# A change to a kernel

A Trainium2 kernel in Tile for eight cores. Each change is traced through the code before it is run; then its result is given, and at the end why.

## The inputs

From the reference program:

~~~python
kernel_name = 'mk_adaln_d1_jaxref_r4_3e44fa'
_drawn_inputs = setup_float32
def setup_float32(seed: int=0):
    np.random.seed(seed)
    _w = jnp.asarray
    def _L0_attn_setup():
        import jax, jax.numpy as jnp
        import numpy as np
        DIM = 256
        HEADS = 16
        HEAD_DIM = DIM // HEADS
        ROPE_BASE = 500000.0
        SCALE = HEAD_DIM ** (-0.5)
        def _rope_cos_sin(T, dtype=jnp.float32):
            inv_freq = 1.0 / ROPE_BASE ** (jnp.arange(0, HEAD_DIM, 2, dtype=jnp.float32) / HEAD_DIM)
            t = jnp.arange(T, dtype=jnp.float32)
            freqs = t[:, None] * inv_freq[None, :]
            emb = jnp.concatenate([freqs, freqs], axis=-1)
            return (jnp.cos(emb).astype(dtype), jnp.sin(emb).astype(dtype))
        def _rotate_half(x):
            x1, x2 = jnp.split(x, 2, axis=-1)
            return jnp.concatenate([-x2, x1], axis=-1)
        def _apply_rope(x, cos, sin):
            return x * cos + _rotate_half(x) * sin
        key = jax.random.key(0)
        k1, k2, k3 = jax.random.split(key, 3)
        B, T = (4, 1024)
        x = jax.random.normal(k1, (B, T, DIM), dtype=jnp.float32)
        W_qkv = jax.random.normal(k2, (DIM, 3 * DIM), dtype=jnp.float32) * DIM ** (-0.5)
        W_out = jax.random.normal(k3, (DIM, DIM), dtype=jnp.float32) * DIM ** (-0.5)
        return {'x': x, 'W_qkv': W_qkv, 'W_out': W_out}
    _L0_attn_in = _L0_attn_setup()
    def _L0_ffn_setup():
        import jax, jax.numpy as jnp
        import numpy as np
        E = 8
        K = 2
        CF = 1.25
        key = jax.random.key(0)
        kx, kr, kg, ku, kd = jax.random.split(key, 5)
        D, F = (256, 1024)
        x = jax.random.normal(kx, (4, 512, D), dtype=jnp.float32)
        router_w = 0.02 * jax.random.normal(kr, (E, D), dtype=jnp.float32)
        wg = jax.random.normal(kg, (E, D, F), dtype=jnp.float32) / np.sqrt(D)
        wu = jax.random.normal(ku, (E, D, F), dtype=jnp.float32) / np.sqrt(D)
        wd = jax.random.normal(kd, (E, F, D), dtype=jnp.float32) / np.sqrt(F)
        return {'x': x, 'router_w': router_w, 'wg': wg, 'wu': wu, 'wd': wd}
    _L0_ffn_in = _L0_ffn_setup()
    _L0_c = _w((lambda *s: np.random.randn(*s).astype(np.float32) * 0.05)(2, 256))
    _L0_wmod = _w((lambda *s: np.random.randn(*s).astype(np.float32) * 0.05)(256, 6 * 256) * 256 ** (-0.5))
    _d = {'L0_attn_x': _L0_attn_in['x'], 'L0_attn_W_qkv': _L0_attn_in['W_qkv'], 'L0_attn_W_out': _L0_attn_in['W_out'], 'L0_ffn_router_w': _L0_ffn_in['router_w'], 'L0_ffn_wg': _L0_ffn_in['wg'], 'L0_ffn_wu': _L0_ffn_in['wu'], 'L0_ffn_wd': _L0_ffn_in['wd'], 'L0_c': _L0_c, 'L0_wmod': _L0_wmod}
    _x0 = _d['L0_attn_x']
    _d['L0_attn_x'] = jax.random.normal(jax.random.fold_in(jax.random.key(0), 1), (2, 2048, 256), dtype=_x0.dtype)
    del _x0
    return _d
def setup_float32(seed=0):
    import zlib
    import numpy as np
    out = dict(_drawn_inputs(seed))
    spreads = {}
    factors = {'L0_attn_W_qkv': 7.195, 'L0_attn_W_out': 6.558}
    for name, (base, spread) in spreads.items():
        noise = np.random.default_rng([zlib.crc32(name.encode()), seed]).standard_normal(out[name].shape)
        drawn = base * np.exp(spread * noise) if base else spread * noise
        out[name] = jnp.asarray(drawn.astype(out[name].dtype))
    for name, factor in factors.items():
        out[name] = (out[name] * factor).astype(out[name].dtype)
    return out
def setup_inputs():
    return {k: jnp.asarray(v).astype(jnp.bfloat16) for k, v in setup_float32(0).items()}
~~~

## The kernel

This version passes the check below.

~~~python
import numpy as np
import ml_dtypes
import concourse.bass as bass
from concourse import mybir
from concourse.libnrt import CoreAddress, get_dma_mask_from_physical, logical_to_physical_core_id
BF = mybir.dt.bfloat16
F32 = mybir.dt.float32
U32 = mybir.dt.uint32
I32 = mybir.dt.int32
I16 = mybir.dt.int16
AF = mybir.ActivationFunctionType
ALU = mybir.AluOpType
AX = mybir.AxisListType
G8 = [list(range(8))]
CORES = ("core_a", "core_b", "hbm")
CAP = 640
NTH = 16
NPASS = 5
BIG = 1024.0
TILE_ORDER = "slots are in tile order: a later chunk has no row of an exchanged tile, or the repair runs"
INC0 = 3 * 16 + 4 * 8
def input_shard_spec():
    return {
        "L0_attn_x": ("core_a", ("core_b", "hbm"), None),
        "L0_c": ("core_a", None),
        "L0_ffn_wg": (CORES, None, None),
        "L0_ffn_wu": (CORES, None, None),
        "L0_ffn_wd": (CORES, None, None),
    }
def _const_bf():
    p = np.arange(128)
    ident = np.eye(128)
    upper = (p[:, None] < p[None, :]).astype(np.float64)
    ones = np.ones((128, 128))
    blk = (p[:, None] // 16 == p[None, :] // 16).astype(np.float64)
    iota = np.broadcast_to(p[None, :], (128, 128))
    return np.concatenate([ident, upper, ones, blk, iota], 1).astype(ml_dtypes.bfloat16)
def _const_f32():
    p = np.arange(128)
    ident = np.eye(128)
    prow = p[:, None].astype(np.float64)
    thr = np.broadcast_to(np.arange(1, NTH + 1)[None, :], (128, NTH))
    i8 = np.broadcast_to(np.arange(8)[None, :], (128, 8))
    i5 = np.broadcast_to(np.arange(5)[None, :], (128, 5))
    c1 = np.broadcast_to((np.arange(8)[None, :] * 4 + np.arange(4)[:, None] + 1).reshape(1, 32), (128, 32))
    lim = np.broadcast_to(np.repeat([0, 0, 0, 4096], 8)[None, :], (128, 32))
    return np.concatenate([ident, prow, thr, i8, i5, c1, lim], 1).astype(np.float32)
def _const_core():
    inv = (1.0 / 500000.0 ** (np.arange(0, 16, 2, dtype=np.float32) / np.float32(16))).astype(np.float32)
    t = np.arange(2048, dtype=np.float32)
    fr = t[:, None] * inv[None, :]
    emb = np.concatenate([fr, fr], 1).astype(np.float32)
    cos, sin = np.cos(emb), np.sin(emb).copy()
    sin[:, :8] *= -1.0
    bf, f = [], []
    for r in range(8):
        b = (r % 4) * 512
        c, s = cos[b:b + 512], sin[b:b + 512]
        ctok = c.reshape(4, 128, 16).transpose(1, 0, 2).reshape(128, 64)
        stok = s.reshape(4, 128, 16).transpose(1, 0, 2).reshape(128, 64)
        cT = np.tile(c.T, (8, 1)) * 0.25
        sT = np.tile(s.T, (8, 1)) * 0.25
        bf.append(np.concatenate([ctok, stok, cT, sT], 1))
        f.append(np.broadcast_to((np.arange(8) // 4 == r // 4).astype(np.float32)[None], (128, 8)))
    return np.concatenate(bf, 0).astype(ml_dtypes.bfloat16), np.concatenate(f, 0).astype(np.float32)
def kernel(tc, ins, outs):
    nc = tc.nc
    V, S, P, T = nc.vector, nc.scalar, nc.gpsimd, nc.tensor
    out = outs[0]
    cbf_d = nc.inline_tensor(_const_bf(), "cbf")
    cf_d = nc.inline_tensor(_const_f32(), "cf32")
    kb, kf = _const_core()
    ccb_d = nc.inline_tensor(kb, "ccb")
    ccf_d = nc.inline_tensor(kf, "ccf")
    hall = nc.dram_tensor("hall", [4096, 256], BF)
    part = nc.dram_tensor("part", [4096, 256], BF)
    pool_cm = tc.sbuf_pool(name="sb", bufs=1)
    ps_cm = tc.psum_pool(name="ps", bufs=8)
    with pool_cm as sb, ps_cm as ps:
        def st(shape, dt, name, bufs=None):
            return sb.tile(shape, dt, name=name) if bufs is None else sb.tile(shape, dt, name=name, bufs=bufs)
        def bank(dt=F32, n=512):
            return ps.tile([128, n], dt, tag="bk", name="bk")
        x = st([128, 4, 256], BF, "x")
        nc.sync.dma_start(out=x[:], in_=ins["L0_attn_x"][0].rearrange("(t p) d -> p t d", p=128))
        cT = st([128, 2], BF, "cT")
        nc.scalar.dma_start(out=cT[:], in_=ins["L0_c"][0].rearrange("(k p) -> p k", p=128))
        S.preload_act_table_set("natural_log_exp_and_others")
        wmod = st([128, 2, 1536], BF, "wmod")
        wmod_v = ins["L0_wmod"].rearrange("(k p) n -> p k n", p=128)
        nc.sync.dma_start(out=wmod[:, :, 0:512], in_=wmod_v[:, :, 0:512])
        cbf = st([128, 640], BF, "cbf_s")
        nc.sync.dma_start(out=cbf[:], in_=cbf_d[:, :])
        wqkv = st([128, 2, 768], BF, "wqkv")
        wqkv_v = ins["L0_attn_W_qkv"].rearrange("(k p) n -> p k n", p=128)
        nc.sync.dma_start(out=wqkv[:, :, 256:768], in_=wqkv_v[:, :, 256:768])
        nc.sync.dma_start(out=wqkv[:, :, 0:256], in_=wqkv_v[:, :, 0:256])
        pid = nc.sync.partition_id()
        ccb = st([128, 1152], BF, "ccb_s")
        nc.sync.dma_start(out=ccb[:], in_=ccb_d[bass.ds(pid * 128, 128), :])
        ccf = st([128, 8], F32, "ccf_s")
        nc.sync.dma_start(out=ccf[:], in_=ccf_d[bass.ds(pid * 128, 128), :])
        cf = st([128, 222], F32, "cf_s")
        nc.sync.dma_start(out=cf[:], in_=cf_d[:, :])
        nc.sync.dma_start(out=wmod[:, :, 512:1536], in_=wmod_v[:, :, 512:1536])
        wo = st([128, 2, 256], BF, "wo")
        nc.sync.dma_start(out=wo[:], in_=ins["L0_attn_W_out"].rearrange("(k p) n -> p k n", p=128))
        rw = st([8, 256], BF, "rw")
        nc.sync.dma_start(out=rw[:], in_=ins["L0_ffn_router_w"][:, :])
        wg = st([128, 2, 1024], BF, "wg")
        nc.sync.dma_start(out=wg[:], in_=ins["L0_ffn_wg"][0].rearrange("(k p) n -> p k n", p=128))
        wu = st([128, 2, 1024], BF, "wu")
        nc.sync.dma_start(out=wu[:], in_=ins["L0_ffn_wu"][0].rearrange("(k p) n -> p k n", p=128))
        wd = st([128, 8, 256], BF, "wd")
        nc.sync.dma_start(out=wd[:], in_=ins["L0_ffn_wd"][0].rearrange("(k p) n -> p k n", p=128))
        ident, upper, ones, blk, iota = (cbf[:, i * 128:(i + 1) * 128] for i in range(5))
        identf = cf[:, 0:128]
        prow = cf[:, 128:129]
        thr_m = cf[:, 129:145]
        i8 = cf[:, 145:153]
        i5 = cf[:, 153:158]
        c1 = cf[:, 158:190]
        lim = cf[:, 190:222]
        cosk = ccb[:, 0:64].rearrange("p (t d) -> p t d", t=4)
        sink = ccb[:, 64:128].rearrange("p (t d) -> p t d", t=4)
        cosq = ccb[:, 128:640]
        sinq = ccb[:, 640:1152]
        order = tc.manual_schedule(engines={mybir.EngineType.PE, mybir.EngineType.Activation, mybir.EngineType.DVE})
        order.__enter__()
        pidv = nc.vector.snap(nc.vector.partition_id() & 4)
        wz = st([128, 512], BF, "wz")
        V.memset(wz[:], 0.0)
        def warm(n, src=None):
            pw = bank()
            for _ in range(n):
                T.matmul(pw[:], wz[:, 0:128], wz[:] if src is None else src, start=True, stop=True)
        warm(10)
        epsb = st([128, 1], F32, "epsb")
        V.memset(epsb[:], 1e-5)
        tiny = st([128, 1], F32, "tiny")
        V.memset(tiny[:], 1e-37)
        th = st([128, 2], F32, "th")
        stt1 = st([128, 4, 6], F32, "stt1")
        mv1 = st([128, 4, 2], F32, "mv1")
        rs1 = st([128, 4], F32, "rs1")
        xn = st([128, 4, 256], BF, "xn")
        def stats1(t):
            V.bn_stats(stt1[:, t, :], x[:, t, :])
            V.bn_aggr(mv1[:, t, :], stt1[:, t, :])
        def rstd1(h):
            hs = slice(2 * h, 2 * h + 2)
            S.activation(rs1[:, hs], mv1[:, hs, 1], AF.Ln, bias=epsb[:])
            S.activation(rs1[:, hs], rs1[:, hs], AF.Exp, scale=-0.5)
        V.tensor_scalar(th[:], cT[:], -1.0, 80.0, op0=ALU.mult, op1=ALU.min)
        S.activation(th[:], th[:], AF.Exp)
        S.activation(th[:], th[:], AF.Ln, bias=1.0)
        S.activation(th[:], th[:], AF.Exp, scale=-1.0)
        stats1(0)
        stats1(1)
        rstd1(0)
        sil = st([128, 2], F32, "sil")
        hl = st([128, 2, 2], BF, "hl")
        V.tensor_tensor(sil[:], th[:], cT[:], op=ALU.mult)
        V.bn_stats(stt1[:, 2, :], x[:, 2, :])
        V.tensor_copy(hl[:, :, 0], sil[:])
        V.bn_aggr(mv1[:, 2, :], stt1[:, 2, :])
        V.tensor_tensor(hl[:, :, 1], sil[:], hl[:, :, 0], op=ALU.subtract)
        stats1(3)
        rstd1(1)
        srep = st([128, 4, 128], BF, "srep")
        P.tensor_copy(srep[:], hl[:].rearrange("p k h -> p (k h)").unsqueeze(2).to_broadcast([128, 4, 128]))
        def mod_T(mT, cols):
            for i, c in enumerate(cols):
                for k in range(2):
                    for h in range(2):
                        T.matmul(mT[:, i:i + 1], wmod[:, k, c:c + 128], hl[:, k, h:h + 1], start=(k + h == 0), stop=(k + h == 2))
        mT = bank()
        mod_T(mT, (0, 128, 256, 384))
        modc = st([128, 8], F32, "modc")
        for t in range(2):
            V.tensor_scalar(xn[:, t, :], x[:, t, :], mv1[:, t, 0:1], rs1[:, t:t + 1], op0=ALU.subtract, op1=ALU.mult)
        V.tensor_copy(modc[:, 0:2], mT[:, 0:2])
        V.tensor_scalar(modc[:, 2:4], mT[:, 2:4], 1.0, None, op0=ALU.add)
        for t in range(2, 4):
            V.tensor_scalar(xn[:, t, :], x[:, t, :], mv1[:, t, 0:1], rs1[:, t:t + 1], op0=ALU.subtract, op1=ALU.mult)
        hT = st([128, 2, 512], BF, "hT")
        for hf in range(2):
            pt = [bank(BF, 1024), bank(BF, 1024)]
            cs = slice(hf * 256, hf * 256 + 256)
            for k in range(2):
                for u in range(2):
                    T.transpose(pt[k][:, u * 128:(u + 1) * 128], xn[:, 2 * hf + u, k * 128:(k + 1) * 128], ident)
            V.tensor_scalar(hT[:, 0, cs], pt[0][:, 0:256], modc[:, 2:3], modc[:, 0:1], op0=ALU.mult, op1=ALU.add)
            S.activation(hT[:, 1, cs], pt[1][:, 0:256], AF.Identity, scale=modc[:, 3:4], bias=modc[:, 1:2])
        wqs = st([128, 2, 256], BF, "wqs")
        w3 = wqkv[:, :, 0:256].rearrange("p k (h d) -> p k h d", d=16)
        o3 = wqs[:].rearrange("p k (h d) -> p k h d", d=16)
        P.tensor_copy(o3[:, :, :, 0:8], w3[:, :, :, 8:16])
        P.tensor_copy(o3[:, :, :, 8:16], w3[:, :, :, 0:8])
        ksb = st([128, 4, 256], BF, "ksb")
        vsb = st([128, 4, 2, 132], BF, "vsb")
        P.memset(vsb[:, :, :, 128:129], 1.0)
        pks = []
        for t in range(4):
            pk = bank()
            for k in range(2):
                T.matmul(pk[:], hT[:, k, t * 128:(t + 1) * 128], wqkv[:, k, 256:768], start=(k == 0), stop=(k == 1))
            pks.append(pk)
        vv = [pk[:, 256:512].rearrange("p (g c) -> p g c", g=2) for pk in pks]
        S.copy(ksb[:, 0, :], pks[0][:, 0:256])
        V.tensor_copy(vsb[:, 0, :, 0:128], vv[0])
        S.copy(ksb[:, 1, :], pks[1][:, 0:256])
        S.copy(vsb[:, 1, :, 0:128], vv[1])
        for t in (2, 3):
            S.copy(ksb[:, t, :], pks[t][:, 0:256])
        for t in (2, 3):
            S.copy(vsb[:, t, :, 0:128], vv[t])
        qf = st([128, 2, 512], BF, "qf")
        qa = st([128, 2, 512], BF, "qa")
        qb = st([128, 2, 512], BF, "qb")
        qt = st([128, 2, 512], BF, "qt")
        pqs = []
        for g in range(2):
            pr = bank()
            for k in range(2):
                T.matmul(pr[:], wqs[:, k, g * 128:(g + 1) * 128], hT[:, k, :], start=(k == 0), stop=(k == 1))
            pq = bank()
            for k in range(2):
                T.matmul(pq[:], wqkv[:, k, g * 128:(g + 1) * 128], hT[:, k, :], start=(k == 0), stop=(k == 1))
            pqs.append((pq, pr))
        mT2 = bank()
        mod_T(mT2, (768, 896, 1024, 1152))
        pg = bank()
        for i, c in enumerate((512, 1280)):
            n = 0
            for k in range(2):
                for h in range(2):
                    T.matmul(pg[:, i * 256:(i + 1) * 256], srep[:, k * 2 + h, :], wmod[:, k, c:c + 256], start=(n == 0), stop=(n == 3))
                    n += 1
        kt1 = st([128, 4, 256], BF, "kt1")
        kt2 = st([128, 4, 256], BF, "kt2")
        kft = st([128, 4, 256], BF, "kft")
        def krope(u):
            us = slice(2 * u, 2 * u + 2)
            k4 = ksb[:, us, :].rearrange("p t (h d) -> p t h d", d=16)
            a4 = kt1[:, us, :].rearrange("p t (h d) -> p t h d", d=16)
            b4 = kt2[:, us, :].rearrange("p t (h d) -> p t h d", d=16)
            V.tensor_tensor(b4[:, :, :, 0:8], k4[:, :, :, 8:16], sink[:, us, 0:8].unsqueeze(2).to_broadcast([128, 2, 16, 8]), op=ALU.mult)
            V.tensor_tensor(b4[:, :, :, 8:16], k4[:, :, :, 0:8], sink[:, us, 8:16].unsqueeze(2).to_broadcast([128, 2, 16, 8]), op=ALU.mult)
            V.tensor_tensor(a4, k4, cosk[:, us, :].unsqueeze(2).to_broadcast([128, 2, 16, 16]), op=ALU.mult)
            V.tensor_tensor(kt1[:, us, :], kt1[:, us, :], kt2[:, us, :], op=ALU.add)
            V.tensor_scalar(kt2[:, us, :], kt1[:, us, :], 0.0, None, op0=ALU.min)
        def kexp(u):
            us = slice(2 * u, 2 * u + 2)
            S.activation(kt2[:, us, :], kt2[:, us, :], AF.Exp)
        def kmax(u):
            us = slice(2 * u, 2 * u + 2)
            V.tensor_scalar(kt1[:, us, :], kt1[:, us, :], 0.0, None, op0=ALU.max)
        def kfeat(u):
            us = slice(2 * u, 2 * u + 2)
            V.tensor_tensor(kft[:, us, :], kt1[:, us, :], kt2[:, us, :], op=ALU.add)
        krope(0)
        kexp(0)
        krope(1)
        S.copy(qb[:, 0, :], pqs[0][1][:])
        kexp(1)
        kmax(0)
        kmax(1)
        kfeat(0)
        kfeat(1)
        S.copy(qa[:, 0, :], pqs[0][0][:])
        S.copy(qb[:, 1, :], pqs[1][1][:])
        S.copy(qa[:, 1, :], pqs[1][0][:])
        V.tensor_tensor(qa[:, 0, :], qa[:, 0, :], cosq, op=ALU.mult)
        for g in range(2):
            P.tensor_tensor(qb[:, g, :], qb[:, g, :], sinq, op=ALU.mult)
        kvc = st([128, 2, 17], F32, "kvc")
        kvm = st([128, 2, 128], F32, "kvm")
        pvs = [bank(), bank()]
        for t in range(4):
            for g in range(2):
                T.matmul(pvs[g][:, 0:129], kft[:, t, g * 128:(g + 1) * 128], vsb[:, t, g, 0:129], start=(t == 0), stop=(t == 3))
        pm = bank()
        for i, c in enumerate((768, 1024)):
            for k in range(2):
                T.matmul(pm[:, i * 256:(i + 1) * 256], srep[:, k * 2, :], wmod[:, k, c:c + 256], start=(k == 0), stop=(k == 1))
        for g in range(2):
            V.tensor_tensor(kvm[:, g, :], pvs[g][:, 0:128], blk, op=ALU.mult)
            S.copy(kvc[:, g, 16:17], pvs[g][:, 128:129])
        V.tensor_reduce(kvc[:, :, 0:16], kvm[:].rearrange("p g (h v) -> p g v h", v=16), axis=AX.X, op=ALU.add)
        kvr = st([128, 8, 34], F32, "kvr")
        with tc.collective(replica_groups=G8, shared_outs=[kvr[:]], sems=1, stream="kv") as cc:
            inc = cc.remote_dma_broadcast_einops(kvr[:], kvc[:].rearrange("p g f -> p (g f)"), remote_sem=cc.sems[0], repeat="R p f -> S p R f")
            cc.wait_inc(cc.sems[0], inc, acquire=[kvr[:]])
        pgs = st([128, 512], F32, "pgs")
        gab = st([128, 512], F32, "gab")
        S.activation(pgs[:], pg[:], AF.Sign, bias=tiny[:])
        S.activation(gab[:], pg[:], AF.Abs)
        V.tensor_tensor(qa[:, 1, :], qa[:, 1, :], cosq, op=ALU.mult)
        for g in range(2):
            V.tensor_tensor(qa[:, g, :], qa[:, g, :], qb[:, g, :], op=ALU.add)
            V.tensor_scalar(qt[:, g, :], qa[:, g, :], 0.0, None, op0=ALU.min)
            S.activation(qt[:, g, :], qt[:, g, :], AF.Exp)
        V.scalar_tensor_tensor(gab[:, 0:256], gab[:, 0:256], 0.25, pgs[:, 0:256], op0=ALU.max, op1=ALU.mult)
        wog = st([128, 2, 256], BF, "wog")
        P.tensor_tensor(wog[:], wo[:], gab[:, 0:256].unsqueeze(1).to_broadcast([128, 2, 256]), op=ALU.mult)
        kvs = st([128, 2, 17], F32, "kvs")
        V.tensor_reduce(kvs[:].rearrange("p g f -> p (g f)"), kvr[:, bass.ds(pidv, 4), :].rearrange("p r f -> p f r"), axis=AX.X, op=ALU.add)
        warm(4, qt[:, 0, :])
        warm(2, qt[:, 1, :])
        for g in range(2):
            V.tensor_scalar(qa[:, g, :], qa[:, g, :], 0.0, None, op0=ALU.max)
        V.tensor_tensor(qf[:, 0, :], qa[:, 0, :], qt[:, 0, :], op=ALU.add)
        bdk = st([128, 2, 128], BF, "bdk")
        bds = st([128, 2, 8], BF, "bds")
        V.tensor_tensor(bds[:], kvs[:, :, 16:17].to_broadcast([128, 2, 8]), blk[:, 0:128:16].unsqueeze(1).to_broadcast([128, 2, 8]), op=ALU.mult)
        V.tensor_tensor(qf[:, 1, :], qa[:, 1, :], qt[:, 1, :], op=ALU.add)
        for g in range(2):
            V.tensor_tensor(bdk[:, g, :].rearrange("p (h v) -> p h v", v=16), kvs[:, g, 0:16].unsqueeze(1).to_broadcast([128, 8, 16]),
                            blk.rearrange("p (h v) -> p h v", v=16), op=ALU.mult)
        warm(2, qf[:, 0, :])
        S.copy(modc[:, 4:6], mT2[:, 0:2])
        S.activation(modc[:, 6:8], mT2[:, 2:4], AF.Identity, bias=1.0)
        rT = st([128, 2, 8], BF, "rT")
        rTs = st([128, 2, 8], BF, "rTs")
        pr_ = bank(BF, 1024)
        for k in range(2):
            T.transpose(pr_[:, k * 8:(k + 1) * 8], rw[:, k * 128:(k + 1) * 128], ident[0:8, 0:8])
        S.copy(rT[:], pr_[:, 0:16].rearrange("p (k e) -> p k e", k=2))
        for k in range(2):
            S.mul(rTs[:, k, :], pr_[:, k * 8:(k + 1) * 8], modc[:, 6 + k:7 + k])
        sbr = st([128, 2, 128], BF, "sbr")
        P.tensor_copy(sbr[:], modc[:, 4:6].unsqueeze(2).to_broadcast([128, 2, 128]))
        sbbc = st([128, 256], BF, "sbbc")
        cbbc = st([128, 256], BF, "cbbc")
        sbbc0 = st([128, 1], F32, "sbbc0")
        S.copy(sbbc[:], pm[:, 0:256])
        S.activation(cbbc[:], pm[:, 256:512], AF.Identity, bias=1.0)
        S.copy(sbbc0[:], pm[:, 0:1])
        P.tensor_scalar(gab[:, 256:512], gab[:, 256:512], 0.25, None, op0=ALU.max)
        P.tensor_tensor(gab[:, 256:512], gab[:, 256:512], pgs[:, 256:512], op=ALU.mult)
        zt = st([128, 8, 256], BF, "zt")
        P.memset(zt[:, 1:8, :], 0.0)
        P.memset(zt[:, 0, 8:256], 0.0)
        P.tensor_scalar(zt[:, 0, 0:8], kvr[:, :, 0], 0.0, None, op0=ALU.mult)
        part_z = part[:, :].rearrange("(j p a) d -> j p a d", p=128, a=8)
        for j in range(4):
            nc.sync.dma_start(out=part_z[j], in_=zt[:])
        pas = []
        def pa(t):
            return pas[t][:, 0:256]
        pd = bank()
        for t in range(4):
            for g in range(2):
                T.matmul(pd[:, t * 16 + g * 8:t * 16 + g * 8 + 8], qf[:, g, t * 128:(t + 1) * 128], bds[:, g, :], start=True, stop=True)
        pns = [bank(), bank()]
        def pn(t):
            return pns[t // 2][:, (t % 2) * 256:(t % 2) * 256 + 256]
        for t in range(4):
            for g in range(2):
                T.matmul(pn(t)[:, g * 128:(g + 1) * 128], qf[:, g, t * 128:(t + 1) * 128], bdk[:, g, :], start=True, stop=True)
        rden = st([128, 64], F32, "rden")
        V.tensor_scalar(rden[:], pd[:, 0:64], 1e-6, None, op0=ALU.max)
        V.reciprocal(rden[:], rden[:])
        warm(1)
        o_ = st([128, 4, 256], BF, "o_")
        oT = st([128, 4, 2, 128], BF, "oT")
        x1 = st([128, 4, 256], F32, "x1")
        stt2 = st([128, 4, 6], F32, "stt2")
        mv2 = st([128, 4, 2], F32, "mv2")
        rs2 = st([128, 4], F32, "rs2")
        h2n = st([128, 4, 256], BF, "h2n")
        h2b = st([128, 4, 256], BF, "h2b")
        h2T = st([128, 4, 2, 128], BF, "h2T")
        for t in range(4):
            V.tensor_tensor(o_[:, t, :].rearrange("p (h v) -> p h v", v=16), pn(t).rearrange("p (h v) -> p h v", v=16),
                            rden[:, t * 16:(t + 1) * 16].unsqueeze(2).to_broadcast([128, 16, 16]), op=ALU.mult)
        def oTr(t):
            pt = bank(BF, 1024)
            for g in range(2):
                T.transpose(pt[:, g * 128:(g + 1) * 128], o_[:, t, g * 128:(g + 1) * 128], ident)
            S.copy(oT[:, t].rearrange("p g c -> p (g c)"), pt[:, 0:256])
        def wout(t):
            pas.append(bank())
            T.matmul(pa(t), ident, x[:, t, :], start=True, stop=False)
            for g in range(2):
                T.matmul(pa(t), oT[:, t, g, :], wog[:, g, :], start=False, stop=(g == 1))
        oTr(0)
        oTr(1)
        wout(0)
        oTr(2)
        wout(1)
        oTr(3)
        wout(2)
        wout(3)
        pbr = bank()
        for k in range(2):
            T.matmul(pbr[:, 0:8], sbr[:, k, :], rT[:, k, :], start=(k == 0), stop=(k == 1))
        tie = st([128, 8], F32, "tie")
        brs = st([128, 8], F32, "brs")
        P.tensor_scalar(tie[:], i8, -1e-6, None, op0=ALU.mult)
        def stats2(t):
            V.bn_stats(stt2[:, t, :], pa(t))
            V.bn_aggr(mv2[:, t, :], stt2[:, t, :])
        def rstd2(h):
            hs = slice(2 * h, 2 * h + 2)
            S.activation(rs2[:, hs], mv2[:, hs, 1], AF.Ln, bias=epsb[:])
            S.activation(rs2[:, hs], rs2[:, hs], AF.Exp, scale=-0.5)
        def norm2(t):
            V.tensor_scalar(h2n[:, t, :], x1[:, t, :], mv2[:, t, 0:1], rs2[:, t:t + 1], op0=ALU.subtract, op1=ALU.mult)
        pl = bank()
        def router(t):
            pt = bank(BF, 1024)
            for k in range(2):
                T.transpose(pt[:, k * 128:(k + 1) * 128], h2n[:, t, k * 128:(k + 1) * 128], ident)
            return pt
        def logits(t):
            for k in range(2):
                T.matmul(pl[:, t * 8:(t + 1) * 8], h2T[:, t, k, :], rTs[:, k, :], start=(k == 0), stop=(k == 1))
        def hcopy(t, pt):
            S.copy(h2T[:, t].rearrange("p k c -> p (k c)"), pt[:, 0:256])
        stats2(0)
        S.copy(x1[:, 0, :], pa(0))
        stats2(1)
        S.copy(x1[:, 1, :], pa(1))
        rstd2(0)
        stats2(2)
        S.copy(x1[:, 2, :], pa(2))
        norm2(0)
        stats2(3)
        S.copy(x1[:, 3, :], pa(3))
        rstd2(1)
        norm2(1)
        S.copy(brs[:], pbr[:, 0:8])
        P.tensor_tensor(tie[:], tie[:], brs[:], op=ALU.add)
        pt0 = router(0)
        hcopy(0, pt0)
        pt1 = router(1)
        norm2(2)
        hcopy(1, pt1)
        pt2 = router(2)
        norm2(3)
        hcopy(2, pt2)
        logits(0)
        pt3 = router(3)
        logits(1)
        logits(2)
        V.tensor_copy(h2T[:, 3].rearrange("p k c -> p (k c)"), pt3[:, 0:256])
        logits(3)
        lg = st([128, 4, 8], F32, "lg")
        V.tensor_tensor(lg[:], pl[:, 0:32].rearrange("p (t e) -> p t e", t=4), tie[:].unsqueeze(1).to_broadcast([128, 4, 8]), op=ALU.add)
        mx = st([128, 4, 8], F32, "mx")
        for t in range(4):
            V.max(mx[:, t, :], lg[:, t, :])
        ex = st([128, 4, 8], F32, "ex")
        V.tensor_tensor(ex[:], lg[:], mx[:, :, 0:1].to_broadcast([128, 4, 8]), op=ALU.subtract)
        S.activation(ex[:], ex[:], AF.Exp)
        msk = st([128, 4, 8], F32, "msk")
        V.tensor_tensor(msk[:], lg[:], mx[:, :, 1:2].to_broadcast([128, 4, 8]), op=ALU.is_ge)
        V.tensor_tensor(msk[:], msk[:], ex[:], op=ALU.mult)
        den = st([128, 4], F32, "den")
        V.tensor_reduce(den[:], ex[:], axis=AX.X, op=ALU.add)
        p12 = st([128, 4], F32, "p12")
        V.tensor_reduce(p12[:], msk[:], axis=AX.X, op=ALU.add)
        V.scalar_tensor_tensor(den[:], den[:], 1e-6, p12[:], op0=ALU.mult, op1=ALU.add)
        V.reciprocal(den[:], den[:])
        wsel = st([128, 8, 4], F32, "wsel")
        V.tensor_tensor(wsel[:].rearrange("p e t -> p t e"), msk[:], den[:].unsqueeze(2).to_broadcast([128, 4, 8]), op=ALU.mult)
        w_r = st([128, 8, 4], F32, "w_r")
        with tc.collective(replica_groups=G8, shared_outs=[w_r[:]], sems=1, stream="w") as cc:
            inc = cc.remote_dma_broadcast_einops(w_r[:], wsel[:], remote_sem=cc.sems[0], rearrange="R p S f -> S p R f")
            cc.wait_inc(cc.sems[0], inc, acquire=[w_r[:]])
        order.__exit__(None, None, None)
        iotax = st([128, 128, 32], BF, "iotax")
        z0 = st([128, 1], F32, "z0")
        P.tensor_scalar(z0[:], w_r[:, 0, 0:1], 0.0, None, op0=ALU.mult)
        for cq in range(4):
            S.activation(iotax[:, :, cq * 8:cq * 8 + 8], iota.unsqueeze(2).to_broadcast([128, 128, 8]), AF.Identity, bias=z0[:])
        ev = st([128, 4, 8, 256], BF, "ev")
        i5x = st([128, 5, 32], BF, "i5x")
        P.tensor_copy(i5x[:], i5.unsqueeze(2).to_broadcast([128, 5, 32]))
        scn = st([128, 65], F32, "scn")
        zer = st([128, 64], F32, "zer")
        P.memset(zer[:], 0.0)
        P.memset(scn[:, 0:1], 0.0)
        P.tensor_tensor(h2b[:], h2n[:], cbbc[:].unsqueeze(1).to_broadcast([128, 4, 256]), op=ALU.mult)
        P.tensor_tensor(h2b[:, :, 1:256], h2b[:, :, 1:256], sbbc[:, 1:256].unsqueeze(1).to_broadcast([128, 4, 255]), op=ALU.add)
        sb0 = st([128, 1], F32, "sb0")
        P.tensor_scalar(sb0[:], w_r[:, 0, 0:1], 0.0, sbbc0[:], op0=ALU.mult, op1=ALU.add)
        P.tensor_scalar(h2b[:, :, 0], h2b[:, :, 0], sb0[:], None, op0=ALU.add)
        with tc.collective(replica_groups=G8, shared_outs=[hall[:, :]], sems=1, stream="h") as cc:
            inc = cc.remote_dma_broadcast_einops(hall[:, :], h2b[:], remote_sem=cc.sems[0], repeat="R p t d -> S (R t p) d")
            cc.wait_inc(cc.sems[0], inc, acquire=[hall[:, :]])
        wf = w_r[:].rearrange("p r t -> p (r t)")
        base = st([128, 4, 32], BF, "base")
        P.tensor_scalar(base[:, 0, :], prow.to_broadcast([128, 32]), -128.0, None, op0=ALU.add)
        P.tensor_copy(base[:, 1, :], c1)
        wt = w_r[:].rearrange("p r t -> p t r")
        b4 = base[:].rearrange("p a (t r) -> p a t r", t=4)
        V.tensor_copy(b4[:, 2], wt)
        V.tensor_tensor(b4[:, 3], wt, b4[:, 2], op=ALU.subtract)
        thr = st([128, NTH], F32, "thr", 2)
        lo = st([128, 1], F32, "lo", 2)
        V.memset(lo[:], 1e-30)
        step = 1.0 / NTH
        V.tensor_scalar(thr[:], thr_m, step, None, op0=ALU.mult)
        wb = wf.unsqueeze(2).to_broadcast([128, 32, NTH])
        for i in range(NPASS):
            cmp_ = st([128, 32, NTH], BF, "cmp", 2)
            pc = bank()
            for eng, j0, j1 in ((V, 0, 20), (V, 20, 32)):
                eng.tensor_tensor(cmp_[:, j0:j1, :], wb[:, j0:j1, :], thr[:].unsqueeze(1).to_broadcast([128, j1 - j0, NTH]), op=ALU.is_ge)
            for j in range(8):
                T.matmul(pc[:, 0:4 * NTH], ones, cmp_[:, 4 * j:4 * j + 4, :].rearrange("p a b -> p (a b)"), start=(j == 0), stop=(j == 7))
            last = i == NPASS - 1
            prep = st([128, NTH], F32, "prep", 2)
            if last:
                V.tensor_scalar(prep[:, 0:1], lo[:], step, None, op0=ALU.add)
            else:
                V.tensor_scalar(prep[:], thr_m, step / NTH, lo[:], op0=ALU.mult, op1=ALU.add)
            cnt = st([128, NTH], F32, "cnt", 2)
            V.tensor_reduce(cnt[:], pc[:, 0:4 * NTH].rearrange("p (a b) -> p b a", b=NTH), axis=AX.X, op=ALU.add)
            kj = st([128, NTH], F32, "kj", 2)
            kk = st([128, 1], F32, "kk", 2)
            V.tensor_scalar(kj[:], cnt[:], float(CAP) + 0.5, 0.0, op0=ALU.is_gt, op1=ALU.add, accum_out=kk[:])
            lo_n = st([128, 1], F32, "lo", 2)
            if last:
                hi_ = st([128, 1], F32, "hi_")
                V.scalar_tensor_tensor(hi_[:], kk[:], step, prep[:, 0:1], op0=ALU.mult, op1=ALU.add)
                V.scalar_tensor_tensor(lo_n[:], kk[:], step, lo[:], op0=ALU.mult, op1=ALU.add)
            else:
                thr = st([128, NTH], F32, "thr", 2)
                V.scalar_tensor_tensor(thr[:], kk[:].to_broadcast([128, NTH]), step, prep[:], op0=ALU.mult, op1=ALU.add)
                V.scalar_tensor_tensor(lo_n[:], kk[:], step, lo[:], op0=ALU.mult, op1=ALU.add)
                step /= NTH
            lo = lo_n
        gb16 = st([128, 2, 32], BF, "gb16")
        g4 = gb16[:].rearrange("p a (t r) -> p a t r", t=4)
        V.tensor_scalar(g4[:, 0], wt, hi_[:], None, op0=ALU.is_ge)
        V.scalar_tensor_tensor(g4[:, 1], wt, lo[:], g4[:, 0], op0=ALU.is_ge, op1=ALU.subtract)
        gflat = gb16[:].rearrange("p a c -> p (a c)")
        pp2 = bank()
        T.matmul(pp2[:, 0:64], ones, gflat, start=True, stop=True)
        pp = bank()
        T.matmul(pp[:, 0:64], upper, gflat, start=True, stop=True)
        V.tensor_tensor_scan(scn[:, 1:65], pp2[:, 0:64], zer[:], 0.0, op0=ALU.add, op1=ALU.add)
        ab = st([128, 2, 32], F32, "ab")
        V.scalar_tensor_tensor(ab[:].rearrange("p a c -> p (a c)"), scn[:, 0:64], -BIG, pp[:, 0:64], op0=ALU.add, op1=ALU.add)
        V.tensor_tensor(ab[:], ab[:], gb16[:], op=ALU.mult)
        order2 = tc.manual_schedule(engines={mybir.EngineType.PE, mybir.EngineType.DVE})
        order2.__enter__()
        posi = st([128, 3, 32], I16, "posi")
        V.scalar_tensor_tensor(posi[:, 0, :], ab[:, 0, :], BIG, ab[:, 1, :], op0=ALU.add, op1=ALU.add)
        V.tensor_scalar(posi[:, 2, :], posi[:, 0, :], 7, None, op0=ALU.logical_shift_right)
        V.tensor_scalar(posi[:, 1, :], posi[:, 0, :], 127, None, op0=ALU.bitwise_and)
        A = st([128, 128, 32], BF, "A")
        oh5 = st([128, 5, 32], BF, "oh5")
        pay = st([128, 4, 5, 32], BF, "pay")
        pi = bank()
        def build(eng, q):
            cs = slice(q * 8, q * 8 + 8)
            eng.tensor_tensor(A[:, :, cs], iotax[:, :, cs], posi[:, 1, cs].unsqueeze(1).to_broadcast([128, 128, 8]), op=ALU.is_equal)
        V.tensor_tensor(oh5[:], i5x[:], posi[:, 2, :].unsqueeze(1).to_broadcast([128, 5, 32]), op=ALU.is_equal)
        V.tensor_tensor(pay[:], oh5[:].unsqueeze(1).to_broadcast([128, 4, 5, 32]), base[:].unsqueeze(2).to_broadcast([128, 4, 5, 32]), op=ALU.mult)
        build(V, 0)
        build(V, 1)
        build(V, 2)
        build(V, 3)
        for c in range(32):
            T.matmul(pi[:, 0:20], A[:, :, c], pay[:, :, :, c].rearrange("p a b -> p (a b)"), start=(c == 0), stop=(c == 31))
        inv = st([128, 4, 5], F32, "inv")
        V.tensor_copy(inv[:, 0, :], pi[:, 0:5])
        idg = st([128, 5], I32, "idg")
        V.scalar_tensor_tensor(idg[:], pi[:, 5:10], 128.0, inv[:, 0, :], op0=ALU.mult, op1=ALU.add)
        V.tensor_copy(inv[:, 1:4, :], pi[:, 5:20].rearrange("p (a b) -> p a b", b=5))
        gidx = idg[:].bitcast(U32)
        wsl = st([128, 5], F32, "wsl")
        V.tensor_tensor(wsl[:], inv[:, 2, :], inv[:, 3, :], op=ALU.add)
        emp = st([128, 5], F32, "emp")
        V.tensor_scalar(emp[:], inv[:, 1, :], 0.5, 8192.0, op0=ALU.is_lt, op1=ALU.mult)
        ids = st([128, 5], I32, "ids")
        idf = st([128, 5], F32, "idf")
        V.scalar_tensor_tensor(idf[:], inv[:, 1, :], 128.0, inv[:, 0, :], op0=ALU.mult, op1=ALU.add)
        V.tensor_tensor(ids[:], idf[:], emp[:], op=ALU.add)
        sidx = ids[:].bitcast(U32)
        late = st([128, 2, 32], F32, "late")
        late_n = st([128, 1], F32, "late_n")
        late_r = st([128, 8], F32, "late_r")
        late_t = st([128, 1], F32, "late_t")
        late_s = st([128, 1], BF, "late_s")
        flag = st([128, 1], I32, "flag")
        V.tensor_tensor(late[:, 0, :], posi[:, 0, :], lim, op=ALU.is_ge)
        V.scalar_tensor_tensor(late[:, 1, :], posi[:, 0, :], float(CAP), late[:, 0, :], op0=ALU.is_lt, op1=ALU.mult)
        V.tensor_reduce(late_n[:], late[:, 1, :], axis=AX.X, op=ALU.add)
        order2.__exit__(None, None, None)
        hg = [st([128, 256], BF, f"hg{c}") for c in range(5)]
        for c in range(5):
            P.indirect_dma_start(out=hg[c][:], out_offset=None, in_=hall[:, :],
                                 in_offset=bass.IndirectOffsetOnAxis(ap=gidx[:, c:c + 1], axis=0),
                                 bounds_check=4095, oob_is_err=False)
        hgT = st([128, 2, 640], BF, "hgT")
        act = st([128, 8, 640], BF, "act")
        yo = [st([128, 256], BF, f"yo{c}") for c in range(5)]
        acc = st([128, 4, 8, 256], BF, "acc")
        sg = [st([128, 256], F32, f"sg{i}") for i in range(4)]
        nsg = [0]
        scat = []
        early = []
        def load_T(c):
            pt = bank(BF, 1024)
            for k in range(2):
                T.transpose(pt[:, k * 128:(k + 1) * 128], hg[c][:, k * 128:(k + 1) * 128], ident)
            V.tensor_copy(hgT[:, :, c * 128:(c + 1) * 128], pt[:, 0:256].rearrange("p (k s) -> p k s", k=2))
        def gate_up(f, c0, c1_):
            a, b = c0 * 128, c1_ * 128
            p12_ = bank() if b - a <= 256 else None
            n = b - a
            for h, w in enumerate((wg, wu)):
                for k in range(2):
                    T.matmul(p12_[:, h * 256:h * 256 + n], w[:, k, f * 128:(f + 1) * 128], hgT[:, k, a:b], start=(k == 0), stop=(k == 1))
            s_ = sg[nsg[0] % 4]
            nsg[0] += 1
            S.activation(s_[:, 0:n], p12_[:, 0:n], AF.Silu)
            V.tensor_tensor(act[:, f, a:b], s_[:, 0:n], p12_[:, 256:256 + n], op=ALU.mult)
        def down(c):
            py = bank()
            for f in range(8):
                T.matmul(py[:, 0:256], act[:, f, c * 128:(c + 1) * 128], wd[:, f, :], start=(f == 0), stop=(f == 7))
            V.tensor_scalar(yo[c][:], py[:, 0:256], wsl[:, c:c + 1], None, op0=ALU.mult)
            si = P.indirect_dma_start(out=part[:, :], out_offset=bass.IndirectOffsetOnAxis(ap=sidx[:, c:c + 1], axis=0),
                                      in_=yo[c][:], in_offset=None, bounds_check=4095, oob_is_err=False)
            for o in scat:
                tc.declare_no_dep(si.ins, o.ins, reason="each expert slot holds a different token row")
            for o in early:
                tc.declare_no_dep(si.ins, o.ins, reason=TILE_ORDER)
            scat.append(si)
        ev_free = [acc[:], ev[:]]
        part_v = part[:, :].rearrange("(s t p) d -> s t p d", t=4, p=128)
        out_v = out.rearrange("b s d -> (b s) d").rearrange("(r t p) d -> t p r d", t=4, p=128)
        y = st([128, 4, 256], BF, "y")
        one = st([128, 1], F32, "one")
        between = st([128, 1], F32, "between")
        rgate = st([128, 256], F32, "rgate")
        x1g = st([128, 4, 256], F32, "x1g")
        with tc.collective(replica_groups=G8, shared_outs=ev_free + [late_r[:]], sems=11, stream="c") as cc:
            def exchange(t):
                inc = cc.remote_dma_broadcast_einops(acc[:, t], part_v[:, t], remote_sem=cc.sems[t], rearrange="R S p d -> S p R d", local_sem=cc.sems[9])
                cc.wait_inc(cc.sems[t], inc, acquire=[acc[:, t]])
                for o in scat[t + 2:]:
                    tc.declare_no_dep(cc.last_trigger.ins, o.ins, reason=TILE_ORDER)
                early.append(cc.last_trigger)
            pcs = {}
            def residual(t):
                pcs[t] = bank()
                T.matmul(pcs[t][:, 0:256], identf, x1g[:, t, :], start=True, stop=False)
            def combine(t):
                for r in range(8):
                    T.matmul(pcs[t][:, 0:256], ident, acc[:, t, r, :], start=False, stop=(r == 7))
                V.tensor_tensor(y[:, t, :], pcs[t][:, 0:256], gab[:, 256:512], op=ALU.mult)
            def peer(arm):
                rank = arm.logical % 8
                me = logical_to_physical_core_id(arm.logical, arm.node_id_4)
                root = logical_to_physical_core_id(arm.logical - rank, arm.node_id_4)
                return rank, CoreAddress.from_physical(root), get_dma_mask_from_physical(me, root)
            def send(t, rank, dst, mask):
                cc.remote_dma(ev[:, t, rank, :], y[:, t, :], remote_sem=cc.sems[4 + t], pid=dst.pnc, routing_id=dst.rid,
                              dma_engine_mask=mask, local_sem=cc.sems[8])
            def store(tiles, last):
                for arm in tc.SwitchCoreId([mybir.EngineType.Pool, mybir.EngineType.SP], n=128):
                    rank, dst, mask = peer(arm)
                    if rank == 0:
                        cc.wait_entry_barrier(synchronizes=[])
                        for t in tiles:
                            cc.wait_inc(cc.sems[4 + t], INC0, acquire=[ev[:, t, 1:8, :]])
                            nc.sync.dma_start(out=out_v[t, :, 0, :], in_=y[:, t, :])
                            nc.sync.dma_start(out=out_v[t, :, 1:8, :], in_=ev[:, t, 1:8, :])
                    else:
                        for t in tiles:
                            send(t, rank, dst, mask)
                        if last:
                            cc.wait_inc(cc.sems[8], 4 * bin(mask).count("1"), acquire_for_writing=[y[:]], block_collective=True)
            order3 = tc.manual_schedule(engines={mybir.EngineType.PE, mybir.EngineType.DVE, mybir.EngineType.Activation, mybir.EngineType.Pool})
            order3.__enter__()
            inc = cc.remote_dma_broadcast_einops(late_r[:].unsqueeze(2), late_n[:], remote_sem=cc.sems[10], repeat="R p f -> S p R f", local_sem=cc.sems[9])
            cc.wait_inc(cc.sems[10], inc, acquire=[late_r[:]])
            warm(8)
            load_T(0)
            warm(1)
            for f in range(8):
                gate_up(f, 0, 1)
                if f == 3:
                    load_T(1)
                if f == 5:
                    load_T(2)
                    V.tensor_scalar(one[:], hgT[:, 0, 0:1], 0.0, 1.0, op0=ALU.mult, op1=ALU.add)
                if f == 7:
                    V.tensor_scalar(rgate[:], gab[:, 256:512], one[:], None, op0=ALU.mult)
                    V.reciprocal(rgate[:], rgate[:])
                    P.tensor_tensor(x1g[:], x1[:], rgate[:].unsqueeze(1).to_broadcast([128, 4, 256]), op=ALU.mult)
            for f in range(8):
                gate_up(f, 1, 3)
                if f == 2:
                    load_T(3)
                if f == 4:
                    load_T(4)
            down(0)
            for f in range(8):
                if f == 4:
                    V.tensor_reduce(late_t[:], late_r[:], axis=AX.X, op=ALU.add)
                    V.tensor_copy(late_s[:], late_t[:])
                if f == 6:
                    pl_ = bank()
                    T.matmul(pl_[:, 0:1], ones, late_s[:], start=True, stop=True)
                    V.tensor_copy(flag[:], pl_[:, 0:1])
                gate_up(f, 3, 5)
                if f == 0:
                    down(1)
                    exchange(0)
                if f == 2:
                    down(2)
            exchange(1)
            down(3)
            down(4)
            residual(0)
            combine(0)
            P.memset(between[:], 0.0)
            exchange(2)
            store((0,), False)
            exchange(3)
            residual(1)
            warm(3)
            combine(1)
            residual(2)
            residual(3)
            warm(4)
            combine(2)
            combine(3)
            order3.__exit__(None, None, None)
            store((1, 2, 3), True)
            cc.wait_inc(cc.sems[9], 5 * nc.gpsimd.remote_dma_broadcast_local_sem_inc, acquire_for_writing=[part[:, :], late_n[:]], block_collective=True)
        redo = nc.values_load(flag[0:1, 0:1], engines=[mybir.EngineType.Pool, mybir.EngineType.SP, mybir.EngineType.PE, mybir.EngineType.DVE], min_val=0, max_val=1 << 20)
        with tc.If(redo > 0):
            with tc.collective(replica_groups=G8, shared_outs=[acc[:], ev[:]], sems=6, stream="r") as cr:
                for t in range(3):
                    inc = cr.remote_dma_broadcast_einops(acc[:, t], part_v[:, t], remote_sem=cr.sems[t], rearrange="R S p d -> S p R d")
                    cr.wait_inc(cr.sems[t], inc, acquire=[acc[:, t]])
                for t in range(3):
                    residual(t)
                    combine(t)
                    inc = cr.remote_dma_broadcast_einops(ev[:, t], y[:, t, :], remote_sem=cr.sems[3 + t], repeat="R p d -> S p R d")
                    cr.wait_inc(cr.sems[3 + t], inc, acquire=[ev[:, t]])
                    nc.sync.dma_start(out=out_v[t], in_=ev[:, t])
~~~

## The check

Each version is built for the chip and then run in the instruction-level simulator with its race detector on. The run must end, and the outputs must be finite and agree with the reference within bounds. A version can fail by a data race, a semaphore race, a deadlock, NaN or inf, wrong values, a read of memory that it has not written, or a refusal by the build. The simulator fills memory that was never written with NaN and refuses most reads of bytes that still belong to an earlier tile. Tile gives a tile its slot at its first write; tiles of one tag take their slots in the order in which the code first writes them, while other ready work may be reordered; a deadlock over slots is found when the kernel is built. The race detector takes semaphore waits and drains, with what follows from them, as order. Queue order serves between TensorE's matmuls and transposes, except in the row-tile case below; on another engine it does not order a compute instruction's write after an earlier compute instruction's read, whatever the distance. It also counts as data races, when nothing orders them, two engines on one PSUM bank and 32-partition quadrant, reads included; two matmuls from different row tiles of one tiling mode into one bank and quadrant; and two Pool instructions in which different Q7 cores both read or both write the same 16 partitions, the cores being counted from each operand's start partition. A wait on an engine's compute instruction covers its earlier compute instructions. Most reads of SBUF or PSUM bytes last written under another tensor's name are refused, padding included.

## Change 1, to the kernel above

~~~diff
--- before.py
+++ after.py
@@ -42,7 +42,7 @@
     thr = np.broadcast_to(np.arange(1, NTH + 1)[None, :], (128, NTH))
     i8 = np.broadcast_to(np.arange(8)[None, :], (128, 8))
     i5 = np.broadcast_to(np.arange(5)[None, :], (128, 5))
-    c1 = np.broadcast_to((np.arange(8)[None, :] * 4 + np.arange(4)[:, None] + 1).reshape(1, 32), (128, 32))
+    c1 = np.broadcast_to((np.arange(8)[None, :] * 4 + np.arange(4)[::-1][:, None] + 1).reshape(1, 32), (128, 32))
     lim = np.broadcast_to(np.repeat([0, 0, 0, 4096], 8)[None, :], (128, 32))
     return np.concatenate([ident, prow, thr, i8, i5, c1, lim], 1).astype(np.float32)
 def _const_core():
@@ -495,7 +495,7 @@
         base = st([128, 4, 32], BF, "base")
         P.tensor_scalar(base[:, 0, :], prow.to_broadcast([128, 32]), -128.0, None, op0=ALU.add)
         P.tensor_copy(base[:, 1, :], c1)
-        wt = w_r[:].rearrange("p r t -> p t r")
+        wt = w_r[:].rearrange("p r t -> p t r")[:, ::-1, :]
         b4 = base[:].rearrange("p a (t r) -> p a t r", t=4)
         V.tensor_copy(b4[:, 2], wt)
         V.tensor_tensor(b4[:, 3], wt, b4[:, 2], op=ALU.subtract)
~~~

### Trace

1. Hunk 1 reverses the tile index in the host constant `c1`: column `t'*8 + r` now holds `r*4 + (3-t') + 1`. It is read through `cf[:, 158:190]` into `base[:, 1, :]`. Hunk 2 reverses the middle axis of the view `wt` of `w_r`, shape `[128, 4, 8]`. It is read into `base[:, 2]`, `base[:, 3]` and both halves of `gb16`. No tag, bank, semaphore or shape changes.

2. Is the reversed view a legal operand? Dim 0 is still the partition. The later dims become step -1 over 4 and step 4 over 8, from offset 3. VectorE reads it in a copy, a subtract and two compares, on fp32 at 4-byte-aligned addresses. The Trainium skill's VectorE page names step -1 among the steps its fast mode accepts, so negative steps exist in hardware. How slicing treats `::-1` at build time is not printed; nothing shown refuses it.

3. Do token ids still match their weights? Column `t'=0, r=0` has weight `w_r[p,0,3]` and `c1 = 4`. The id is `4*128 + (p-128) = 384+p`, which is tile 3 of rank 0. Column `t'=3, r=7` has `w_r[p,7,0]` and `c1 = 29`, giving `29*128-128+p = 3584+p`, tile 0 of rank 7. Values 1..32 are exact in bf16. Gather, scatter and weight agree. The threshold search reads `wf`, which is unreversed, and only counts.

4. Which slots do the tiles take now? `tensor_tensor_scan` runs over columns in `t'` order, so tile 3 comes first and tile 0 last. Top-2 of 8 over 4096 tokens averages 1024 candidates per expert, above `CAP = 640`, so about 160 slots fall to each tile if evenly spread. Tile 3 takes roughly 0..159, tile 2 160..319, tile 1 320..479 and tile 0 480..639. Tile 0 then sits in chunks 3 and 4, tile 1 in chunks 2 and 3.

5. Does the repair still run? `lim` is 0 for columns 0..23 and 4096 for the rest. Every selected slot below 640 in the first three groups is late, so the count is positive on every core. A partition's sum over eight cores is at most 8*24 = 192, exact in bf16, and `flag` stays far below `1 << 20`. `redo > 0` holds, and the repair resends tiles 0, 1 and 2 after the scatters. Tile 3, not repaired, is exchanged after all five scatters because `scat[5:]` is empty. Final values therefore come out right even if the early exchanges carried incomplete rows.

6. Is each early exchange ordered against the scatters into its rows? Code order is `down(0)`, `down(1)`, `exchange(0)`, `down(2)`, `exchange(1)`, `down(3)`, `down(4)`, `exchange(2)`, `exchange(3)`. `exchange(0)` reads `part_v[:, 0]` when `scat` holds two entries, then enters `early`. In `down(3)` and `down(4)`, `for o in early: tc.declare_no_dep(si.ins, o.ins, reason=TILE_ORDER)` removes the write-after-read edge. Before the change those chunks held no tile 0 rows. Now chunks 3 and 4 write about 160 rows of tile 0, bytes that `exchange(0)` reads.

7. Could another wait order them by accident? The local completion semaphore `cc.sems[9]` is awaited only at the end of the collective. The wait on `cc.sems[0]` acquires `acc[:, 0]`, first read by `combine(0)`, coded after `down(4)`; it concerns arriving data, not this core's outgoing reads. Scatter 3 waits for `yo[3]` and `sidx`, neither derived from the exchange. Both being issued by Pool does not help: the Trainium skill's DMA page says nothing orders DMAs across the 16 engines and that only the completion semaphore does. No closing line exists.

8. The other pairs: `exchange(1)` reads tile 1 after scatters 0..2, while chunk 3 still writes tile 1, the same fault. `exchange(2)` reads tile 2, in about chunks 1 and 2, already awaited. Scatters among themselves still hit distinct rows, so that declaration remains true.

9. Weighing: pairing and values hold, and the forced repair overwrites stale output. The remaining fault is the unordered DRAM read of `part` by `exchange(0)` and `exchange(1)` against later scatters to the same rows, whose dropped dependency rested on tile order. The `TILE_ORDER` text excuses this when the repair runs, but that is no wait. Whether the detector honours the declaration is not printed. The forecast is a data race on `part`, with a pass through the repair the main alternative.

Verdict before the run: it fails with a data race (chance of passing: 27 in 100).

### Result

The version failed with a data race.

~~~text
concourse.bass_interp.WorkerRaceCondition: Worker process crashed during simulation: 1 (exit code 1), 2 (exit code 1), 3 (exit code 1), 5 (exit code 1), 6 (exit code 1), 7 (exit code 1), 8 (exit code 1)
Worker 1 raised bass_rust.RaceCondition: Single-core race (core 0)
WRITE(part) without proper synchronization with prior op READ(part) that updates collective_1_88 to 64, but this WRITE only waited on collective_1_88 >= 16. The prior op reads the source of core 0's remote-DMA group 9: 7 of 8 directions arrived; core 0 semaphore 105: arrival value 4, this WRITE is ordered after 0; core 4 semaphore 105: arrival value 8, this WRITE is ordered after 0; core 7 semaphore 105: arrival value 8, this WRITE is ordered after 0; core 6 semaphore 105: arrival value 8, this WRITE is ordered after 0; core 2 semaphore 105: arrival value 8, this WRITE is ordered after 0; core [cut]
Prior Instruction I-1080 :  PL RemoteDMABroadcastHostgenTriggerAnt wait:S[DMASW7_88]>=16 out=[dt.bfloat16@acc_814_set+2048:[[8192, 128], [1, 2048]]] in=[dt.bfloat16@part_set+32768:[[1, 1], [1, 950272]]] contiguous_bytes=512 remote_sem=105 remote_sem_name=collective_4_88 local_sem_update=SyncUpdate(sync_type='semaphore', id=102, ant_name='collective_1_88', update_mode='sem-add-imm', update_value=16, update_reg=None) src_stride_d=262144 src_stride_i=512 src_stride_j=0 dst_stride_s=512 dst_stride_i=262144 dst_stride_j=0 dim_i=128 dim_j=1 dst_shared=False cce=0 cce_dtype=0 replica_group_size=8 por [cut]
Current Instruction I-1094 :  PL DMACopy wait:S[DVE_88]>=190 out=[dt.bfloat16@part_set:[[256, 4096], [1, 256]]] in=[dt.bfloat16@yo3_812_set:[[256, 128], [1, 256]], dt.uint32@ids_773_set+3:[[5, 128], [1, 1]], R[Pool_val_4095_1092]] queue=qPoolDynamic mode=Copy oob_is_err=False cce_op=AluOpType.bypass single_packet=False ant_dge_precooked=False  update:S[DMASW0_88]+=16 layer=timed_kernel
~~~

## Trying a fix

Step 8 found it. I-1080 reads `part_set+32768` into `acc_814_set+2048`, so it is `exchange(1)`; I-1094 scatters `yo3_812_set`. That write waited on `collective_1_88 >= 16`, while the read's update reaches 64. The exchanges must follow the reversed slot order; the message is cut after core 2.

~~~diff
--- before.py
+++ after.py
@@ -647,5 +647,5 @@
                 inc = cc.remote_dma_broadcast_einops(acc[:, t], part_v[:, t], remote_sem=cc.sems[t], rearrange="R S p d -> S p R d", local_sem=cc.sems[9])
                 cc.wait_inc(cc.sems[t], inc, acquire=[acc[:, t]])
-                for o in scat[t + 2:]:
+                for o in scat[5 - t:]:
                     tc.declare_no_dep(cc.last_trigger.ins, o.ins, reason=TILE_ORDER)
                 early.append(cc.last_trigger)
@@ -716,37 +716,37 @@
                 if f == 0:
                     down(1)
-                    exchange(0)
+                    exchange(3)
                 if f == 2:
                     down(2)
-            exchange(1)
+            exchange(2)
             down(3)
             down(4)
+            residual(3)
+            combine(3)
+            P.memset(between[:], 0.0)
+            exchange(1)
+            store((3,), False)
+            exchange(0)
+            residual(2)
+            warm(3)
+            combine(2)
+            residual(1)
             residual(0)
+            warm(4)
+            combine(1)
             combine(0)
-            P.memset(between[:], 0.0)
-            exchange(2)
-            store((0,), False)
-            exchange(3)
-            residual(1)
-            warm(3)
-            combine(1)
-            residual(2)
-            residual(3)
-            warm(4)
-            combine(2)
-            combine(3)
             order3.__exit__(None, None, None)
-            store((1, 2, 3), True)
+            store((2, 1, 0), True)
             cc.wait_inc(cc.sems[9], 5 * nc.gpsimd.remote_dma_broadcast_local_sem_inc, acquire_for_writing=[part[:, :], late_n[:]], block_collective=True)
         redo = nc.values_load(flag[0:1, 0:1], engines=[mybir.EngineType.Pool, mybir.EngineType.SP, mybir.EngineType.PE, mybir.EngineType.DVE], min_val=0, max_val=1 << 20)
         with tc.If(redo > 0):
             with tc.collective(replica_groups=G8, shared_outs=[acc[:], ev[:]], sems=6, stream="r") as cr:
-                for t in range(3):
-                    inc = cr.remote_dma_broadcast_einops(acc[:, t], part_v[:, t], remote_sem=cr.sems[t], rearrange="R S p d -> S p R d")
-                    cr.wait_inc(cr.sems[t], inc, acquire=[acc[:, t]])
-                for t in range(3):
+                for t in (3, 2, 1):
+                    inc = cr.remote_dma_broadcast_einops(acc[:, t], part_v[:, t], remote_sem=cr.sems[3 - t], rearrange="R S p d -> S p R d")
+                    cr.wait_inc(cr.sems[3 - t], inc, acquire=[acc[:, t]])
+                for t in (3, 2, 1):
                     residual(t)
                     combine(t)
-                    inc = cr.remote_dma_broadcast_einops(ev[:, t], y[:, t, :], remote_sem=cr.sems[3 + t], repeat="R p d -> S p R d")
-                    cr.wait_inc(cr.sems[3 + t], inc, acquire=[ev[:, t]])
+                    inc = cr.remote_dma_broadcast_einops(ev[:, t], y[:, t, :], remote_sem=cr.sems[6 - t], repeat="R p d -> S p R d")
+                    cr.wait_inc(cr.sems[6 - t], inc, acquire=[ev[:, t]])
                     nc.sync.dma_start(out=out_v[t], in_=ev[:, t])
~~~

Tile 3 ends near slot 160 and tile 2 near 320, before scatters 2 and 3 begin at 256 and 384. Tile 1 ends near 480, and its exchange skips only scatter 4, from 512. Tile 0 waits for all five. The repair resends tiles 3, 2 and 1 with slots 0 to 5, matching the unchanged `lim`. The risk is an expert with more than 512 rows in tiles 3 to 1, a margin near 32, or a slot order that the reversal upsets. A pass is likely. Chance of passing: 84 in 100.

The patched version passed the check.

The run confirms that the reversed slots and the reversed exchanges pass together; no hunk was run alone, and the patched version was not run on a chip. The patch cures the fault for these inputs and gives up neither the overlap nor the change. `declare_no_dep` still rests on how many rows each tile gets. Mending `lim` would not cure the race: its zeros run the repair whenever tiles 3 to 1 have a selected slot, instead of testing slots against 256, 384 and 512, but it orders no access. The try's "must" is also too strong: issuing the exchanges after all five scatters, with their edges to those scatters kept, would order the same pair, at the price of the overlap.

## Why change 1 failed

The deciding rule is the detector's, as the failing run shows: a declared non-dependency orders nothing, and one DMA's read and a later DMA's write of the same rows, unless they ride one ring, need a wait or drain, direct or through what follows from one, that orders them. The second clause of `TILE_ORDER`, "or the repair runs", holds but orders nothing.

Before the change, tile 0 sat in chunks 0 and 1 and tile 1 in chunks 1 and 2, all scattered before their exchanges.

On the chip a later packet's write follows an earlier packet's read only within one ring. Across the 16 engines nothing orders the two DMAs, by the Trainium skill's DMA page. By the code, though, the failing version resends and stores tiles 0 to 2 again, so only the checker objects (chip not run).

The trace in hindsight. The forecast was right. Step 6 decided it, by finding the removed edge between a scatter and an earlier exchange; step 8 then gave the reported pair.

Step 9's doubt whether "the detector honours the declaration" is settled: the declaration does not excuse overlapping rows. The build also accepted the `[:, ::-1, :]` view that step 2 left open.

The fault of step 6, `exchange(0)` against chunks 3 and 4, is not in the message as printed, which gives one pair from one of the seven workers that crashed. The patched version removes it too, since tile 0 is exchanged last, after all five scatters. The 160 rows per tile are an average, a guess about the data.

To carry over. When a change reorders the slots of a scatter, check every `declare_no_dep` whose reason rests on the old order: recompute which rows each later chunk writes against the rows an earlier exchange still reads. A later repair can correct the values but does not order the accesses.
